# A change to a kernel

A Trainium2 kernel in raw Bass. Each change is traced through the code before it is run; then its result is given, and at the end why.

## The inputs

From the reference program:

~~~python
kernel_name = 'mk_metaformer_d1_conv_nhwc256_r4_212c16'
~~~

The reference program's inputs, by name, type and shape:

~~~text
x: float32 [8, 16, 16, 64]
L0_conv_w_in: float32 [64, 64]
L0_conv_b_in: float32 [64]
L0_conv_dw_kernel: float32 [3, 3, 1, 64]
L0_conv_dw_bias: float32 [64]
L0_conv_ln_gamma: float32 [64]
L0_conv_ln_beta: float32 [64]
L0_conv_w_off: float32 [64, 144]
L0_conv_b_off: float32 [144]
L0_conv_w_mask: float32 [64, 72]
L0_conv_b_mask: float32 [72]
L0_conv_w_out: float32 [64, 64]
L0_conv_b_out: float32 [64]
L0_ffn_Wr: float32 [64, 8]
L0_ffn_br: float32 [8]
L0_ffn_ln_g: float32 [8, 64]
L0_ffn_ln_b: float32 [8, 64]
L0_ffn_W1: float32 [8, 64, 256]
L0_ffn_b1: float32 [8, 256]
L0_ffn_W2: float32 [8, 256, 64]
L0_ffn_b2: float32 [8, 64]
~~~

## The kernel

This version passes the check below. Parts that the changes do not touch are left out, as marked.

~~~python
from contextlib import ExitStack
import concourse.bass as bass
from concourse import mybir
F32 = mybir.dt.float32
F16 = mybir.dt.float16
ALU = mybir.AluOpType
ACT = mybir.ActivationFunctionType
AX = mybir.AxisListType
P = 128
B, H, W, C = 8, 16, 16, 64
G, K2 = 8, 9
GC = C // G
Q = G // 2
S = G * K2
TILES = B * H * W // P
PAIRS = B // 2
TP = TILES // PAIRS
HW = H * W
CELLS, LOC = 4, 5
KC = H * CELLS
NV = GC * 2 * LOC
NP = Q * K2
TR = 4
NG = NP // TR
PB = 6
NBK = NP // PB
WC = 3
SC = S // WC
E, HID = 8, 256
HC = HID // P
HR = 4
DR = 3
W_SCALE = 2.0 ** 8
V_SCALE = 2.0 ** 6
Z_SCALE = 2.0 ** 8
W1_SCALE = 2.0 ** 6
X_SCALE = 2.0 ** 6
LINKS = 41
BR = 33
NR = 97
PE_AT = {"samples_t": 1, "project_out": 4, "router_t": 9, "router": 11, "experts_t": 12, "outputs_t": 28,
         "input_t": 4, "convolve": 8, "project_in": 7, "conv_t": 14, "offsets": 16,
         "expert_in": [18, 19, 20, 21, 22, 23, 24, 25] + [26, 27, 28, 29, 30, 31, 32, 33],
         "expert_out": [21, 21, 22, 23, 24, 25, 26, 27] + [30, 30, 31, 31, 32, 33, 34, 35],
         "bias_1": [3, 5, 7, 9]}
ACT_AT = {"samples_out": 2, "z_out": 10, "router_exp": 16, "zn_out": 13, "outputs_out": 27,
          "pad_image": 5, "block_diagonal": 8, "conv_gelu": 15, "tap_exp": 20, "hat_x_abs": 21, "hat_x": 21,
          "hidden": [20, 20, 21, 22, 23, 24, 25, 26] + [27, 28, 29, 30, 31, 32, 33, 34],
          "row_abs": [23, 25, 27, 30], "row_hat": [24, 26, 28, 31], "row_high": [24, 26, 29, 32],
          "w1_high": [9, 11, 13],
          "row_abs_0": [-1, -1, 4, 12], "row_hat_0": [-1, -1, 5, 13], "row_high_0": [-1, -1, 6, 14]}
DVE_AT = {"input_moments": 0, "input_norm": 2, "input_low": 4, "conv_moments": 5, "image_low": 7, "conv_norm": 8, "coordinates": 12,
          "cells": 13, "row_distance": [14, 15, 16, 17], "tap_weights": 18,
          "residual": 3, "inner_norm": 5, "zn_norm": 7, "zn_low": 9, "route": 9, "expert_weights": 11, "combine": 19,
          "row_distance_0": [-1, -1, -1, 3], "bias_1": [2, 3, 4, 6], "w1_scale": 6, "w1_low": 9}
POOL_AT = {"rstd0": 1, "rstd1": 5, "rstd2": 2, "rstd3": 4, "hat_low": [8, 9, 10, 11],
           "hat_low_0": [-1, 1, 3, 6]}
TAP_SUM_AT = [2, 3, 4, 5]
def first(i):
    return isinstance(i, int) and i == 0
def last(i):
    return isinstance(i, int) and i == PAIRS - 1
CI = {}
# ... lines 64 to 68 left out
NCONST = _at
def build(nc, x, affine, taps, biases, vectors, W1, b1, W2, b2, table, out):
    x_d = x.rearrange("b h w c -> (b h w) c").rearrange("(t p) c -> p t c", p=P)
    out_d = out.rearrange("b h w c -> (b h w) c").rearrange("(t p) c -> p t c", p=P)
    with ExitStack() as ctx:
        def sb(name, shape, dtype=F32):
            return ctx.enter_context(nc.sbuf_tensor(name, shape, dtype))
        def bank(name):
            return ctx.enter_context(nc.psum_tensor(name, [P, 512], F32))
        def sem(name):
            return ctx.enter_context(nc.semaphore(name))
        const = sb("const", [P, NCONST])
        x_tok = sb("x_tok", [P, TILES, C])
        aff = sb("aff", [C + 1, 2 * C + 3 * S + E])
        w_in_s = aff[0:C, 0:C]
# ... lines 84 to 88 left out
        w_in_high = sb("w_in_high", [P, C], F16)
        w_in_low = sb("w_in_low", [C, C], F16)
# ... lines 91 to 104 left out
        before = const[:, CI["before"][0]:CI["before"][1]]
# ... lines 106 to 110 left out
        vbase = [const[:, CI["vbase"][0] + h * S:CI["vbase"][0] + (h + 1) * S]
                 .rearrange("p (q k g) -> p q k g", q=Q, g=2) for h in range(2)]
# ... lines 113 to 120 left out
        xn = sb("xn", [P, TP, C])
# ... lines 122 to 178 left out
        ga_ps = [bank(f"ga_ps{r}") for r in range(2)]
        m_ps = [bank(f"m_ps{r}") for r in range(4)]
        s_x = sem("s_x")
        s_tab = sem("s_tab")
        s_wa = sem("s_wa")
        s_wd = sem("s_wd")
        s_set = sem("s_set")
        s_zero = sem("s_zero")
        s_full = sem("s_full")
        s_dwd = sem("s_dwd")
# ... lines 189 to 197 left out
        s_xn = sem("s_xn")
# ... lines 199 to 217 left out
        s_hat = sem("s_hat")
        s_hlo = sem("s_hlo")
        s_vlo = sem("s_vlo")
        s_ysb = sem("s_ysb")
        s_yt = sem("s_yt")
        s_oneh = sem("s_oneh")
        s_wx = sem("s_wx")
# ... lines 225 to 247 left out
        s_y_rd = sem("s_y_rd")
        s_out = sem("s_out")
        s_st_out = sem("s_st_out")
        N_X, N_TAB, N_WA, N_WD = 16, 16, 16 * 4, 16 * 4
        block = ctx.enter_context(nc.Block())
        @block.sync
        def _(sp):
            sp.dma_start(x_tok[:], x_d).then_inc(s_x, 16)
            sp.dma_start(const[:], table).then_inc(s_tab, 16)
            sp.dma_start(dw_bc.rearrange("p k c -> p (k c)"), taps.to_broadcast([P, K2 * C])).then_inc(s_wa, 16)
            sp.dma_start(aff[:], affine).then_inc(s_wa, 16)
            sp.dma_start(vec[:], vectors).then_inc(s_wa, 16)
            sp.dma_start(bias_raw[:].rearrange("o n c -> o (n c)"), biases).then_inc(s_wa, 16)
            sp.dma_start(w1_raw, W1).then_inc(s_wd, 16)
            sp.dma_start(bias_1, b1).then_inc(s_wd, 16)
            sp.dma_start(w2_s[:].rearrange("p a c -> p (a c)"), W2).then_inc(s_wd, 16)
            sp.dma_start(b2_bc[:], b2.to_broadcast([P, E * C])).then_inc(s_wd, 16)
            with sp.Fori(0, B) as b:
                sp.wait_ge(s_out, b + 1)
                sp.dma_start(out_d[:, bass.ds(2 * b, 2), :], out_s[:, bass.ds(2 * b, 2), :]).then_inc(s_st_out, 16)
            sp.wait_ge(s_st_out, 16 * B)
        @block.gpsimd
        def _(pool):
# ... lines 271 to 274 left out
            pool.memset(inside[:, :, 0:1], 0.0).then_inc(s_zero, 1)
            pool.wait_ge(s_tab, N_TAB)
            pool.wait_ge(s_var[0], 1)
            pool.tensor_tensor(ln_rstd[0][:], ln_var[0][:], mhalf, ALU.pow).then_inc(s_rstd[0], 1)
# ... lines 279 to 288 left out
            def rstd(n, count):
                pool.wait_ge(s_var[n], count)
                pool.tensor_tensor(ln_rstd[n][:], ln_var[n][:], mhalf, ALU.pow).then_inc(s_rstd[n], 1)
            def hat_low(a, t):
                pool.wait_ge(s_haty, TP * a + t + 1)
                words = hat_part[:, bass.ds(a % 2, 1), t * (S * H):(t + 1) * (S * H), :]
                pool.tensor_tensor(words[:, :, :, 0].rearrange("p o n -> p (o n)"), dv[t % DR][:].rearrange("p s y -> p (s y)"),
                                   words[:, :, :, 1].rearrange("p o n -> p (o n)"), ALU.subtract).then_inc(s_hlo, 1)
            def body(j, has_a, has_d):
                for c in range(TP * WC):
                    if c % WC == 0:
                        pool.wait_ge(s_hlo, TP * j + c // WC + 1)
                    if c == 0:
                        pool.wait_ge(s_oneh, j + 1)
                    if c >= 2 or not first(j):
                        pool.wait_ge(s_tr, j * (TP * NG) + (c - 1) * (NG // WC))
                    pool.tensor_tensor(wk[c % 2][:],
                                       hat_y[:, bass.ds(j % 2, 1), c * SC:(c + 1) * SC, :].rearrange("p o s y -> p (o s) y")
                                       .unsqueeze(3).to_broadcast([P, SC, H, CELLS]),
                                       onehot[:, bass.ds(j % 2, 1), c * SC:(c + 1) * SC, :].rearrange("p o s y -> p (o s) y")
                                       .unsqueeze(2).to_broadcast([P, SC, H, CELLS]),
                                       ALU.mult).then_inc(s_wk, 1)
                    if c == POOL_AT["rstd0"] and has_a:
                        rstd(0, j + 2)
                    if c == POOL_AT["rstd2"] and has_d:
                        rstd(2, j)
                    if c == POOL_AT["rstd1"] and has_a:
                        rstd(1, j + 2)
                    if c == POOL_AT["rstd3"] and has_d:
                        rstd(3, j)
                    for t in range(TP):
                        if first(j) and c == POOL_AT["hat_low_0"][t]:
                            hat_low(0, t)
                        if has_a and c == POOL_AT["hat_low"][t]:
                            hat_low(j + 1, t)
# ... lines 324 to 332 left out
        def _(dve):
            chain = [0, 0]
            def link(ins):
                chain[1] += 1
                ins.then_inc(s_chain, 1)
                dve.wait_ge(s_chain, chain[0] + chain[1])
            def moments(n, src, eps, read=None):
                link(dve.tensor_reduce(ln_sum[n][:], src, axis=AX.X, op=ALU.add))
                link(dve.tensor_scalar(ln_mean[n][:], ln_sum[n][:], 1.0 / C, None, ALU.mult))
# ... lines 342 to 348 left out
                link(dve.tensor_reduce(ln_ss[n][:], ln_sq[:], axis=AX.X, op=ALU.add))
                dve.tensor_scalar(ln_var[n][:], ln_ss[n][:], 1.0 / C, eps, ALU.mult, ALU.add).then_inc(s_var[n], 1)
            def normalise(n, dst, count, done):
                dve.wait_ge(s_rstd[n], count)
                dve.tensor_tensor(dst, ln_xc[n][:], ln_rstd[n][:].unsqueeze(2).to_broadcast([P, TP, C]),
                                  ALU.mult).then_inc(done, 1)
            def input_moments(a):
                link(dve.tensor_copy(x_in[:], x_tok[:, bass.ds(a * TP, TP), :]))
                moments(0, x_in[:], 1e-6)
            def input_low(a):
                dve.wait_ge(s_xhi, a + 1)
                src = m_ps[0][0:C, :].rearrange("c (i y x) -> c i y x", i=2, y=H)
                for dx in range(3):
                    lo, hi = max(0, 1 - dx), min(W, W + 1 - dx)
                    ins = dve.tensor_tensor(xpad[C:P, dx, :, 1:H + 1, lo:hi], src[:, :, :, lo + dx - 1:hi + dx - 1],
                                            xpad[0:C, dx, :, 1:H + 1, lo:hi], ALU.subtract)
                ins.then_inc(s_xpad, 1)
            def conv_moments(a):
                dve.wait_ge(s_conv, a + 1)
                moments(1, m_ps[2][:, 0:TP * C].rearrange("p (t c) -> p t c", c=C), 1e-6 * X_SCALE ** 2, (s_conv_rd, a + 1))
            def om_tile(t):
                return m_ps[2 + t // 2][:, 256 * (t % 2):256 * (t % 2) + 3 * S]
            def image_low(a):
                dve.wait_ge(s_vblk, a + 1)
                for i in range(2):
                    for g in range(2):
                        src = m_ps[3 - 3 * i][g * KC:(g + 1) * KC, 0:LOC * C].rearrange("p (l q g c) -> p g q c l", l=LOC, q=Q, g=2)
                        lo, hi = (v[g * KC:(g + 1) * KC, bass.ds(2 * a + i, 1), :, :, g, :]
                                  .rearrange("p o q c l -> p (o q) c l") for v in (v_lo, v_hi))
                        ins = dve.tensor_tensor(lo, src[:, g, :, :, :], hi, ALU.subtract)
                ins.then_inc(s_vlo, 1)
            def coordinates(a):
                dve.wait_ge(s_om, a + 1)
                for t in range(TP):
                    off = om_tile(t)[:, 0:2 * S].rearrange("p (q g k o) -> p q k g o", q=Q, g=2, k=K2)
                    dve.tensor_tensor(u[:, t, :].rearrange("p (q k g) -> p q k g", q=Q, g=2), off[:, :, :, :, 0],
                                      ubase, ALU.add)
                    dve.tensor_tensor(v[:, t, :].rearrange("p (q k g) -> p q k g", q=Q, g=2), off[:, :, :, :, 1],
                                      vbase[t % 2], ALU.add)
                    ins = dve.tensor_reduce(mx[:, t, :], om_tile(t)[:, 2 * S:3 * S].rearrange("p (g k) -> p g k", k=K2),
                                            axis=AX.X, op=ALU.max)
                link(ins)
                for t in range(TP):
                    ins = dve.tensor_tensor(es[:, t, :].rearrange("p (q k g) -> p q k g", q=Q, g=2),
                                            om_tile(t)[:, 2 * S:3 * S].rearrange("p (q g k) -> p q k g", q=Q, g=2),
                                            mx[:, t, :].rearrange("p (q g) -> p q g", g=2).unsqueeze(2)
                                            .to_broadcast([P, Q, K2, 2]), ALU.subtract)
                ins.then_inc(s_es, 1)
            def cells(a):
                uf = u[:].rearrange("p t s -> p (t s)").unsqueeze(2)
                link(dve.tensor_tensor(past[:, :, 1:CELLS], uf.to_broadcast([P, TP * S, CELLS - 1]),
                                       thr.to_broadcast([P, TP * S, CELLS - 1]), ALU.is_ge))
                if not first(a):
                    dve.wait_ge(s_wk, (a - 1) * (TP * WC))
                dve.tensor_tensor(onehot[:, bass.ds(a % 2, 1), :, :].rearrange("p o s c -> p (o s) c"), past[:, :, 0:CELLS],
                                  past[:, :, 1:CELLS + 1], ALU.subtract).then_inc(s_oneh, 1)
                link(dve.tensor_reduce(cell[:], past[:, :, 1:CELLS], axis=AX.X, op=ALU.add))
                link(dve.scalar_tensor_tensor(uloc[:], cell[:], -4.0, u[:].rearrange("p t s -> p (t s)"),
                                              ALU.mult, ALU.add))
                dve.tensor_tensor(dl[:], uloc[:].unsqueeze(2).to_broadcast([P, TP * S, LOC]),
                                  loc.to_broadcast([P, TP * S, LOC]), ALU.subtract).then_inc(s_dl, 1)
            def row_distance(a, t):
                if t >= DR or not first(a):
                    dve.wait_ge(s_hlo, TP * a + (t - DR if t >= DR else 0) + (1 if t >= DR else 0))
                dve.tensor_tensor(dv[t % DR][:], v[:, t, :].unsqueeze(2).to_broadcast([P, S, H]),
                                  pix.to_broadcast([P, S, H]), ALU.subtract).then_inc(s_dv, 1)
            def tap_weights(a):
                dve.wait_ge(s_ex, a + 1)
                exv = ex[:].rearrange("p t (q k g) -> p (t q) k g", q=Q, g=2)
                link(dve.tensor_reduce(esum[:], exv.rearrange("p q k g -> p q g k"), axis=AX.X, op=ALU.add))
                link(dve.reciprocal(rsum[:], esum[:]))
                link(dve.tensor_tensor(mask.rearrange("p (q k g) -> p q k g", k=K2, g=2), exv,
                                       rsum[:].unsqueeze(2).to_broadcast([P, TP * Q, K2, 2]), ALU.mult))
                dve.wait_ge(s_hx, a + 1)
                dve.tensor_tensor(wx[:, bass.ds(a % 2, 1), :, :].rearrange("p o n (g l) -> p (o n g) l", l=LOC),
                                  dl[:], mask.unsqueeze(2).to_broadcast([P, TP * S, LOC]),
                                  ALU.mult).then_inc(s_wx, 1)
            def weigh(j, t, n):
                dve.wait_ge(s_ga, j * (TP * NG) + t * NG + -(-(n + 1) * PB // TR))
                dve.tensor_tensor(
                    prod[t % 2][:, n * PB:(n + 1) * PB, :, :],
                    ga_ps[n % 2][:, 0:PB * NV].rearrange("p (n c l) -> p n c l", n=PB, c=GC),
                    wx[:, bass.ds(j % 2, 1), t * NP + n * PB:t * NP + (n + 1) * PB, :].rearrange("p o n l -> p (o n) l")
                    .unsqueeze(2).to_broadcast([P, PB, GC, 2 * LOC]), ALU.mult).then_inc(s_ga_rd, 1)
            def tap_sum(j, t, q):
                dve.wait_ge(s_ga_rd, j * (TP * NBK) + t * NBK + TAP_SUM_AT[q] + 1)
                if t == 0 and q == 0 and not first(j):
                    dve.wait_ge(s_sT, j)
                ins = dve.tensor_reduce(
                    samp[:, t, 2 * q:2 * q + 2, :],
                    prod[t % 2][:, q * K2:(q + 1) * K2, :, :].rearrange("p k c (g l) -> p g c k l", g=2),
                    axis=AX.XY, op=ALU.add)
                if t == TP - 1 and q == Q - 1:
                    ins.then_inc(s_samp, 1)
            def add_bias_1(q):
                n = slice(q * 512, (q + 1) * 512)
                dve.wait_ge(s_lnb_ps, q + 1)
                dve.tensor_tensor(bias_1[:, n], m_ps[1][C:C + 1, :], bias_1[:, n], ALU.add).then_inc(s_bias, 1)
            def scale_w1():
                dve.wait_ge(s_lnb_ps, HR)
# ... lines 449 to 452 left out
            def low_w1():
# ... lines 454 to 456 left out
                dve.scalar_tensor_tensor(w1_low[NR - 1:NR, :], bias_1, W1_SCALE, w1_low[C:C + 1, :],
                                         ALU.mult, ALU.subtract).then_inc(s_w1, 1)
            def residual(d, weighed=None):
                dve.wait_ge(s_proj, d + 1)
                if last(d):
# ... lines 462 to 464 left out
                dve.tensor_tensor(x2[:], m_ps[1][:, 0:TP * C].rearrange("p (t c) -> p t c", c=C),
                                  x_tok[:, bass.ds(d * TP, TP), :], ALU.add).then_inc(s_x2, 1)
                dve.wait_ge(s_x2, d + 1)
                moments(2, x2[:], 1e-5)
            def inner_norm(d):
                normalise(2, z[:], d + 1, s_z)
                dve.wait_ge(s_z, d + 1)
                moments(3, z[:], 1e-5)
            def zn_low(d):
                dve.wait_ge(s_znt, d + 1)
                dve.scalar_tensor_tensor(zn_both[C:P, :], m_ps[0][0:C, :], Z_SCALE, zn_both[0:C, :],
                                         ALU.mult, ALU.subtract).then_inc(s_znl, 1)
            def route(d):
                dve.wait_ge(s_lg, d + 1)
                dve.tensor_copy(lg[:], m_ps[1][:, 0:TP * E].rearrange("p (t e) -> p t e", e=E)).then_inc(s_lg_rd, 1)
                dve.wait_ge(s_lg_rd, d + 1)
                link(dve.tensor_reduce(lmax[:], lg[:], axis=AX.X, op=ALU.max))
                dve.tensor_tensor(le[:], lg[:], lmax[:].unsqueeze(2).to_broadcast([P, TP, E]),
                                  ALU.subtract).then_inc(s_le, 1)
                for t in range(TP):
                    other = lg[:, t, :].unsqueeze(1).to_broadcast([P, E, E])
                    own = lg[:, t, :].unsqueeze(2).to_broadcast([P, E, E])
                    dve.tensor_tensor(cmp_gt[:, t, :, :], other, own, ALU.is_gt)
                    ins = dve.tensor_tensor(cmp_eq[:, t, :, :], other, own, ALU.is_equal)
                link(ins)
                link(dve.tensor_tensor(cmp_eq[:].rearrange("p t i j -> p t (i j)"), cmp_eq[:].rearrange("p t i j -> p t (i j)"),
                                       before.unsqueeze(1).to_broadcast([P, TP, E * E]), ALU.mult))
                dve.tensor_reduce(rank[:], cmp_gt[:], axis=AX.X, op=ALU.add)
                link(dve.tensor_reduce(rank_eq[:], cmp_eq[:], axis=AX.X, op=ALU.add))
                link(dve.tensor_tensor(rank[:], rank[:], rank_eq[:], ALU.add))
                link(dve.tensor_scalar(top[:], rank[:], 2.0, None, ALU.is_lt))
            def expert_weights(d):
                dve.wait_ge(s_lx, d + 1)
                link(dve.tensor_tensor(ptop[:], lx[:], top[:], ALU.mult))
                link(dve.tensor_reduce(psm[:], ptop[:], axis=AX.X, op=ALU.add))
                link(dve.reciprocal(prs[:], psm[:]))
                link(dve.tensor_tensor(wexp[:], ptop[:], prs[:].unsqueeze(2).to_broadcast([P, TP, E]), ALU.mult))
            def combine(d, i):
                dve.wait_ge(s_yt, 2 * d + i + 1)
                for t in range(2):
                    ins = dve.tensor_tensor(yb[:, t * E:(t + 1) * E, :],
                                            m_ps[2 + t][:, :].rearrange("p (e c) -> p e c", c=C),
                                            b2_bc[:].rearrange("p (e c) -> p e c", c=C), ALU.add)
                ins.then_inc(s_y_rd, 1)
                dve.wait_ge(s_y_rd, 2 * d + i + 1)
                wv = wexp[:, 2 * i:2 * i + 2, :].rearrange("p t e -> p (t e)").unsqueeze(2)
                link(dve.tensor_tensor(yb[:], yb[:],
                                       wv.to_broadcast([P, 2 * E, C]), ALU.mult))
                link(dve.tensor_reduce(ysum[:], yb[:].rearrange("p (t e) c -> p t c e", e=E), axis=AX.X, op=ALU.add))
                dve.tensor_tensor(out_s[:, bass.ds(d * TP + 2 * i, 2), :], ysum[:], x2[:, 2 * i:2 * i + 2, :], ALU.add).then_inc(s_out, 1)
            def body(j, has_a, has_d):
                dve.wait_ge(s_wx, j + 1)
                for m in range(TP * NBK):
                    if has_a:
                        if m == DVE_AT["input_moments"]:
                            input_moments(j + 1)
                        if m == DVE_AT["input_norm"]:
                            normalise(0, xn[:], j + 2, s_xn)
                        if m == DVE_AT["input_low"]:
                            input_low(j + 1)
                        if m == DVE_AT["conv_moments"]:
                            conv_moments(j + 1)
                        if m == DVE_AT["image_low"]:
                            image_low(j + 1)
                        if m == DVE_AT["conv_norm"]:
                            normalise(1, x1n[:], j + 2, s_x1n)
                        if m == DVE_AT["coordinates"]:
                            coordinates(j + 1)
                        if m == DVE_AT["cells"]:
                            cells(j + 1)
                        for t in range(TP):
                            if m == DVE_AT["row_distance"][t]:
                                row_distance(j + 1, t)
                            if first(j) and m == DVE_AT["row_distance_0"][t]:
                                row_distance(0, t)
                        if m == DVE_AT["tap_weights"]:
                            tap_weights(j + 1)
                    if has_d:
                        if m == DVE_AT["residual"]:
                            residual(j - 1, j * (TP * NBK) + m)
                        if m == DVE_AT["inner_norm"]:
                            inner_norm(j - 1)
                        if m == DVE_AT["zn_norm"]:
                            normalise(3, zn[:], j, s_zn)
                        if m == DVE_AT["zn_low"]:
                            zn_low(j - 1)
                        if m == DVE_AT["route"]:
                            route(j - 1)
                        if m == DVE_AT["expert_weights"]:
                            expert_weights(j - 1)
                        if m == DVE_AT["combine"]:
                            combine(j - 1, 0)
                    if first(j):
                        for q in range(HR):
                            if m == DVE_AT["bias_1"][q]:
                                add_bias_1(q)
                        if m == DVE_AT["w1_scale"]:
                            scale_w1()
                        if m == DVE_AT["w1_low"]:
                            low_w1()
                    weigh(j, m // NBK, m % NBK)
                    for q in range(Q):
                        if m % NBK == TAP_SUM_AT[q]:
                            tap_sum(j, m // NBK, q)
                if has_d:
                    combine(j - 1, 1)
            dve.wait_ge(s_x, N_X)
            input_moments(0)
            dve.wait_ge(s_tab, N_TAB)
            dve.wait_ge(s_wa, N_WA)
            dve.tensor_scalar(dw_h, dw_bc, X_SCALE, None, ALU.mult)
            dve.tensor_scalar(w_in_s, w_in_s, V_SCALE, None, ALU.mult)
            dve.tensor_scalar(bias_raw[:, 0, :], bias_raw[:, 0, :], X_SCALE, None, ALU.mult)
            link(dve.tensor_scalar(bias_raw[:, 1, :], bias_raw[:, 1, :], V_SCALE, None, ALU.mult))
            for half in range(2):
                rows = slice(half * C, (half + 1) * C)
                dve.tensor_tensor(dw_high[rows, :, :], ident[rows, rows].unsqueeze(1).to_broadcast([C, K2, C]),
                                  dw_h[rows, :, :], ALU.mult)
                dve.tensor_copy(w_in_high[rows, :], w_in_s)
            dve.wait_ge(s_zero, 1)
            link(dve.tensor_copy(bias[0:1, :, :], bias_raw[:]))
            dve.tensor_tensor(dw_l[0:C, :, :], ident[0:C, 0:C].unsqueeze(1).to_broadcast([C, K2, C]),
                              dw_h[0:C, :, :], ALU.mult)
            dve.tensor_tensor(w_in_low[:], w_in_s, w_in_high[0:C, :], ALU.subtract)
            link(dve.tensor_tensor(bias[BR - 1:BR, :, :], bias_raw[:], bias[0:1, :, :], ALU.subtract))
            dve.tensor_tensor(dw_low[:], dw_l[0:C, :, :], dw_high[0:C, :, :], ALU.subtract).then_inc(s_dwd, 1)
            normalise(0, xn[:], 1, s_xn)
            input_low(0)
            conv_moments(0)
            dve.wait_ge(s_zero, 2)
            image_low(0)
            normalise(1, x1n[:], 1, s_x1n)
            coordinates(0)
            row_distance(0, 0)
            cells(0)
            row_distance(0, 1)
            tap_weights(0)
            row_distance(0, 2)
            body(0, True, False)
            before_loop, chain[1] = chain[1], 0
            with dve.Fori(1, PAIRS - 1) as j:
                chain[0] = (j - 1) * LINKS + before_loop
# ... lines 607 to 613 left out
            zn_low(PAIRS - 1)
            route(PAIRS - 1)
            expert_weights(PAIRS - 1)
            combine(PAIRS - 1, 0)
            combine(PAIRS - 1, 1)
        @block.scalar
        def _(act):
            act.wait_ge(s_zero, 1)
            act.wait_ge(s_wa, N_WA)
            def pad_image(a):
                act.wait_ge(s_xnT, a + 1)
                if not first(a):
                    act.wait_ge(s_vps, a)
                    act.wait_ge(s_conv, a)
                src = m_ps[0][0:C, :].rearrange("c (i y x) -> c i y x", i=2, y=H)
                for dx in range(3):
                    lo, hi = max(0, 1 - dx), min(W, W + 1 - dx)
                    ins = act.copy(xpad[0:C, dx, :, 1:H + 1, lo:hi], src[:, :, :, lo + dx - 1:hi + dx - 1])
                ins.then_inc(s_xhi, 1)
            def block_diagonal(a):
                act.wait_ge(s_vps, a + 1)
                for i in range(2):
                    for g in range(2):
                        src = m_ps[3 - 3 * i][g * KC:(g + 1) * KC, 0:LOC * C].rearrange("p (l q g c) -> p g q c l", l=LOC, q=Q, g=2)
                        ins = act.copy(v_hi[g * KC:(g + 1) * KC, bass.ds(2 * a + i, 1), :, :, g, :]
                                       .rearrange("p o q c l -> p (o q) c l"), src[:, g, :, :, :])
                ins.then_inc(s_vblk, 1)
            def conv_gelu(a):
                act.wait_ge(s_x1nT, a + 1)
                act.activation(x1_t[0:C, :], m_ps[0][0:C, :], ACT.Gelu, bias=bet, scale=gam).then_inc(s_x1t, 1)
            def tap_exp(a):
                act.wait_ge(s_es, a + 1)
                act.activation(ex[:], es[:], ACT.Exp).then_inc(s_ex, 1)
            def hat_x_abs(a):
                act.wait_ge(s_dl, a + 1)
                act.activation(dl[:], dl[:], ACT.Abs).then_inc(s_absl, 1)
            def hat_x(a):
                act.wait_ge(s_absl, a + 1)
                act.activation(dl[:], dl[:], ACT.Relu, bias=1.0 / (W_SCALE * V_SCALE), scale=-1.0 / (W_SCALE * V_SCALE)).then_inc(s_hx, 1)
            def row_abs(a, t):
                act.wait_ge(s_dv, a * TP + t + 1)
                act.activation(dv[t % DR][:], dv[t % DR][:], ACT.Abs).then_inc(s_absv, 1)
            def row_hat(a, t):
                act.wait_ge(s_absv, a * TP + t + 1)
                act.activation(dv[t % DR][:], dv[t % DR][:], ACT.Relu, bias=W_SCALE, scale=-W_SCALE).then_inc(s_hat, 1)
            def row_high(a, t):
                act.wait_ge(s_hat, a * TP + t + 1)
                if t == 0 and not first(a):
                    act.wait_ge(s_wk, (a - 1) * (TP * WC))
                act.copy(hat_part[:, bass.ds(a % 2, 1), t * (S * H):(t + 1) * (S * H), 1].rearrange("p o n -> p (o n)"),
                         dv[t % DR][:].rearrange("p s y -> p (s y)")).then_inc(s_haty, 1)
            def samples_out(d):
                act.wait_ge(s_sT, d + 1)
                act.copy(samp_t[0:C, :], m_ps[1][0:C, :]).then_inc(s_st, 1)
            def z_out(d):
                act.wait_ge(s_zT, d + 1)
                act.copy(z_t[0:C, :], m_ps[1][0:C, :]).then_inc(s_zt, 1)
            def zn_out(d):
                act.wait_ge(s_znT, d + 1)
                act.activation(zn_high[0:C, :], m_ps[0][0:C, :], ACT.Copy, scale=Z_SCALE)
                act.activation(zn_both[0:C, :], m_ps[0][0:C, :], ACT.Copy, scale=Z_SCALE).then_inc(s_znt, 1)
            def router_exp(d):
                act.wait_ge(s_le, d + 1)
                act.activation(lx[:], le[:], ACT.Exp).then_inc(s_lx, 1)
            def hidden(d, n):
                act.wait_ge(s_h, d * (2 * E) + n + 1)
                if n >= HR or last(d):
                    act.wait_ge(s_y_mm, d * (2 * E) + n - HR + 1)
                act.activation(h_t[n % HR][:].rearrange("p a n -> p (a n)"), m_ps[n % 2][:, :], ACT.Gelu,
                               scale=1.0 / (W1_SCALE * Z_SCALE)).then_inc(s_ht, 1)
            def high_w1(n):
                if n < 2:
                    act.wait_ge(s_w1s, 1)
                    act.copy(w1_high[n * C:(n + 1) * C, :], w1_raw).then_inc(s_w1h, 1)
                else:
                    act.wait_ge(s_bias, HR)
                    act.activation(w1_low[C:C + 1, :], bias_1, ACT.Copy, scale=W1_SCALE).then_inc(s_w1h, 1)
            def outputs_out(d, i):
                act.wait_ge(s_y_mm, d * (2 * E) + (i + 1) * E)
                if i == 1 or last(d):
                    act.wait_ge(s_yt, 2 * d + i)
                for b in range(2):
                    ins = act.copy(y_sb[:, 2 * b:2 * b + 2, :].rearrange("p e n -> p (e n)"), m_ps[2 + b][:, :])
                ins.then_inc(s_ysb, 1)
            def body(j, has_a, has_d):
                for n in range(TP * NG):
                    act.wait_ge(s_tr, j * (TP * NG) + n + 1)
                    if n >= 3 or not first(j):
                        act.wait_ge(s_ga, j * (TP * NG) + n - 2)
                    act.copy(wk_t[n % 3][:], tr_ps[n % 2][:, :].rearrange("p (n m) -> p n m", n=TR)).then_inc(s_wkt, 1)
                    if has_d:
                        if n == ACT_AT["samples_out"]:
                            samples_out(j - 1)
                        if n == ACT_AT["z_out"]:
                            z_out(j - 1)
                        if n == ACT_AT["router_exp"]:
                            router_exp(j - 1)
                        if n == ACT_AT["zn_out"]:
                            zn_out(j - 1)
                    if has_a:
                        if n == ACT_AT["pad_image"]:
                            pad_image(j + 1)
                        if n == ACT_AT["block_diagonal"]:
                            block_diagonal(j + 1)
                        if n == ACT_AT["conv_gelu"]:
                            conv_gelu(j + 1)
                        if n == ACT_AT["tap_exp"]:
                            tap_exp(j + 1)
                        if n == ACT_AT["hat_x_abs"]:
                            hat_x_abs(j + 1)
                        if n == ACT_AT["hat_x"]:
                            hat_x(j + 1)
                        for t in range(TP):
                            if first(j) and n == ACT_AT["row_abs_0"][t]:
                                row_abs(0, t)
                            if first(j) and n == ACT_AT["row_hat_0"][t]:
                                row_hat(0, t)
                            if first(j) and n == ACT_AT["row_high_0"][t]:
                                row_high(0, t)
                            if n == ACT_AT["row_abs"][t]:
                                row_abs(j + 1, t)
                            if n == ACT_AT["row_hat"][t]:
                                row_hat(j + 1, t)
                            if n == ACT_AT["row_high"][t]:
                                row_high(j + 1, t)
                    if first(j):
                        for i in range(3):
                            if n == ACT_AT["w1_high"][i]:
                                high_w1(i)
                    if has_d:
                        for unit in range(2 * E):
                            if n == ACT_AT["hidden"][unit]:
                                hidden(j - 1, unit)
                        if n == ACT_AT["outputs_out"]:
                            outputs_out(j - 1, 0)
                if has_d:
                    outputs_out(j - 1, 1)
            pad_image(0)
            act.wait_ge(s_zero, 2)
            block_diagonal(0)
            conv_gelu(0)
            tap_exp(0)
            row_abs(0, 0)
            row_hat(0, 0)
            row_high(0, 0)
            hat_x_abs(0)
            hat_x(0)
            row_abs(0, 1)
            row_hat(0, 1)
# ... lines 763 to 777 left out
        def _(pe):
            pe.wait_ge(s_tab, N_TAB)
            pe.wait_ge(s_wa, N_WA)
            pe.wait_ge(s_dwd, 1)
            def transposes(src, dst):
                for t in range(TP):
                    if t == 0:
                        ins = pe.transpose(dst[:, 0:P], src[:, 0:2, :].rearrange("p t c -> p (t c)"), ident)
                    else:
                        ins = pe.transpose(dst[0:C, t * P:(t + 1) * P], src[:, t, :], ident)
                return ins
            def input_t(a):
                pe.wait_ge(s_xn, a + 1)
                transposes(xn, m_ps[0]).then_inc(s_xnT, 1)
            def convolve(a):
                pe.wait_ge(s_xpad, a + 1)
                for t in range(TP):
                    y0 = (t % 2) * (H // 2)
                    acc = m_ps[2][:, t * C:(t + 1) * C]
                    for k in range(K2):
                        dy, dx = k // 3, k % 3
                        px = xpad[:, dx, t // 2, y0 + dy:y0 + dy + H // 2, :].rearrange("c y x -> c (y x)")
                        pe.matmul(acc, px, dw_high[:, k, :], start=(k == 0), stop=False)
                        pe.matmul(acc, px[0:C, :], dw_low[:, k, :], start=False, stop=False)
                    ins = pe.matmul(acc, ones[:], bias[:, 0, :], start=False, stop=True)
                ins.then_inc(s_conv, 1)
            def project_in(a):
                pe.wait_ge(s_xpad, a + 1)
                for i in range(2):
                    for l in range(LOC):
                        px = xpad[:, min(l, 1), i, 1:H + 1, :].rearrange("c y x -> c (y x)")[:, max(l - 1, 0)::CELLS]
                        there = (ones[:, 0:KC] if l else inside[:].rearrange("r y x -> r (y x)"))
                        for g in range(2):
                            acc = m_ps[3 - 3 * i][g * KC:(g + 1) * KC, l * C:(l + 1) * C]
                            pe.matmul(acc, px, w_in_high[:], start=True, stop=False)
                            pe.matmul(acc, px[0:C, :], w_in_low[:], start=False, stop=False)
                            ins = pe.matmul(acc, there, bias[:, 1, :], start=False, stop=True)
                ins.then_inc(s_vps, 1)
            def conv_t(a, d=None):
                if d is not None:
                    pe.wait_ge(s_znl, d + 1)
                pe.wait_ge(s_x1n, a + 1)
                pe.wait_ge(s_vlo, a + 1)
                transposes(x1n, m_ps[0]).then_inc(s_x1nT, 1)
# ... lines 822 to 884 left out
            def expert_in(d, n):
                if n == 0:
                    pe.wait_ge(s_znl, d + 1)
                if n == 1:
                    pe.wait_ge(s_lg_rd, d + 1)
                if n >= 2:
                    pe.wait_ge(s_ht, d * (2 * E) + n - 1)
                i, e = n // E, n % E
                for a in range(HC):
                    c0 = e * HID + a * P
                    pe.matmul(m_ps[n % 2][:, a * 2 * P:(a + 1) * 2 * P], w1_high[:, c0:c0 + P],
                              zn_both[:, i * 2 * P:(i + 1) * 2 * P], start=True, stop=False)
                    ins = pe.matmul(m_ps[n % 2][:, a * 2 * P:(a + 1) * 2 * P], w1_low[:, c0:c0 + P],
                                    zn_high[:, i * 2 * P:(i + 1) * 2 * P], start=False, stop=True)
                ins.then_inc(s_h, 1)
            def expert_out(d, n, last_es):
                i, e = n // E, n % E
                pe.wait_ge(s_ht, d * (2 * E) + n + 1)
                if n == 0:
                    pe.wait_ge(s_es, last_es)
                if n == E:
                    pe.wait_ge(s_y_rd, 2 * d + 1)
                rows, c0 = (e % 2) * C, (e // 2 % 2) * 2 * P
                for a in range(HC):
                    ins = pe.matmul(m_ps[2 + e // 4][rows:rows + C, c0:c0 + 2 * P], w2_s[:, e * HC + a, :],
                                    h_t[n % HR][:, a, :], start=(a == 0), stop=(a == HC - 1))
                ins.then_inc(s_y_mm, 1)
            def outputs_t(d, i):
                pe.wait_ge(s_ysb, 2 * d + i + 1)
                for t in range(2):
                    for e in range(E // 2):
                        ins = pe.transpose(m_ps[2 + t][:, e * P:(e + 1) * P], y_sb[:, e, t * P:(t + 1) * P], ident)
                ins.then_inc(s_yt, 1)
            def body(j, has_a, has_d):
                for n in range(TP * NG):
                    transpose_weights(j, n)
                    if n > 0:
                        gather(j, n - 1)
                    elif not first(j):
                        gather(j - 1, TP * NG - 1)
                    if has_d:
                        if n == PE_AT["samples_t"]:
                            samples_t(j - 1)
                        if n == PE_AT["project_out"]:
                            project_out(j - 1)
                        if n == PE_AT["router_t"]:
                            router_t(j - 1)
                        if n == PE_AT["router"]:
                            router(j - 1)
                        if n == PE_AT["experts_t"]:
                            experts_t(j - 1, j + 2 if has_a else PAIRS)
                    if first(j):
                        for q in range(HR):
                            if n == PE_AT["bias_1"][q]:
                                bias_product(q)
                    if has_a:
                        if n == PE_AT["input_t"]:
                            input_t(j + 1)
                        if n == PE_AT["convolve"]:
                            convolve(j + 1)
                        if n == PE_AT["project_in"]:
                            project_in(j + 1)
                        if n == PE_AT["conv_t"]:
                            conv_t(j + 1, j - 1 if has_d else None)
                        if n == PE_AT["offsets"]:
                            offsets(j + 1)
                    if has_d:
                        for unit in range(2 * E):
                            if n == PE_AT["expert_in"][unit]:
                                expert_in(j - 1, unit)
                            if n == PE_AT["expert_out"][unit]:
                                expert_out(j - 1, unit, j + 2 if has_a else PAIRS)
                        if n == PE_AT["outputs_t"]:
                            outputs_t(j - 1, 0)
                if has_d:
                    outputs_t(j - 1, 1)
            input_t(0)
            convolve(0)
            project_in(0)
            conv_t(0)
            pe.wait_ge(s_zero, 2)
# ... lines 966 to 1022 left out
def kernel(**inputs):
# ... lines 1024 to 1029 left out
    for name, a in layout(inputs).items():
        a = _np.ascontiguousarray(a)
        arrays[f"in_{name}"] = a
        args.append(nc.dram_tensor(f"in_{name}", a.shape, _mybir.dt.from_np(a.dtype), kind="ExternalInput").ap())
    args.append(nc.dram_tensor("out_dram", (B, H, W, C), F32, kind="ExternalOutput").ap())
# ... lines 1035 to 1038 left out
~~~

## The check

Each version is built for the chip and then run in the instruction-level simulator with its race detector on. The run must end, and the outputs must be finite and agree with the reference within bounds. A version can fail by a data race, a semaphore race, a deadlock, NaN or inf, wrong values, a read of memory that it has not written, or a refusal by the build. The simulator fills memory that was never written with NaN and refuses most reads of bytes that still belong to an earlier tile. The race detector takes semaphore waits and drains, with what follows from them, as order. Queue order serves between TensorE's matmuls and transposes, except in the row-tile case below; on another engine it does not order a compute instruction's write after an earlier compute instruction's read, whatever the distance. It also counts as data races, when nothing orders them, two engines on one PSUM bank and 32-partition quadrant, reads included; two matmuls from different row tiles of one tiling mode into one bank and quadrant; and two Pool instructions in which different Q7 cores both read or both write the same 16 partitions, the cores being counted from each operand's start partition. A wait on an engine's compute instruction covers its earlier compute instructions. Most reads of SBUF or PSUM bytes last written under another tensor's name are refused, padding included.

## Change 1, to the kernel above

~~~diff
--- before.py
+++ after.py
@@ -38,20 +38,20 @@
 LINKS = 41
 BR = 33
 NR = 97
-PE_AT = {"samples_t": 1, "project_out": 4, "router_t": 9, "router": 11, "experts_t": 12, "outputs_t": 28,
+PE_AT = {"samples_t": 1, "project_out": 4, "router_t": 9, "router": 11, "experts_t": 12, "outputs_t": [28, 35],
          "input_t": 4, "convolve": 8, "project_in": 7, "conv_t": 14, "offsets": 16,
          "expert_in": [18, 19, 20, 21, 22, 23, 24, 25] + [26, 27, 28, 29, 30, 31, 32, 33],
          "expert_out": [21, 21, 22, 23, 24, 25, 26, 27] + [30, 30, 31, 31, 32, 33, 34, 35],
          "bias_1": [3, 5, 7, 9]}
-ACT_AT = {"samples_out": 2, "z_out": 10, "router_exp": 16, "zn_out": 13, "outputs_out": 27,
+ACT_AT = {"samples_out": 2, "z_out": 10, "router_exp": 16, "zn_out": 13, "outputs_out": [27, 35],
           "pad_image": 5, "block_diagonal": 8, "conv_gelu": 15, "tap_exp": 20, "hat_x_abs": 21, "hat_x": 21,
           "hidden": [20, 20, 21, 22, 23, 24, 25, 26] + [27, 28, 29, 30, 31, 32, 33, 34],
           "row_abs": [23, 25, 27, 30], "row_hat": [24, 26, 28, 31], "row_high": [24, 26, 29, 32],
           "w1_high": [9, 11, 13],
           "row_abs_0": [-1, -1, 4, 12], "row_hat_0": [-1, -1, 5, 13], "row_high_0": [-1, -1, 6, 14]}
 DVE_AT = {"input_moments": 0, "input_norm": 2, "input_low": 4, "conv_moments": 5, "image_low": 7, "conv_norm": 8, "coordinates": 12,
-          "cells": 13, "row_distance": [14, 15, 16, 17], "tap_weights": 18,
-          "residual": 3, "inner_norm": 5, "zn_norm": 7, "zn_low": 9, "route": 9, "expert_weights": 11, "combine": 19,
+          "one_hots": 13, "distances": 14, "row_distance": [14, 15, 16, 17], "tap_weights": 18,
+          "residual": 3, "inner_norm": 5, "zn_norm": 7, "zn_low": 9, "route": 9, "expert_weights": 11, "outputs_in": [19, 23], "combine": [20, 23],
           "row_distance_0": [-1, -1, -1, 3], "bias_1": [2, 3, 4, 6], "w1_scale": 6, "w1_low": 9}
 POOL_AT = {"rstd0": 1, "rstd1": 5, "rstd2": 2, "rstd3": 4, "hat_low": [8, 9, 10, 11],
            "hat_low_0": [-1, 1, 3, 6]}
@@ -179,6 +179,7 @@
         ga_ps = [bank(f"ga_ps{r}") for r in range(2)]
         m_ps = [bank(f"m_ps{r}") for r in range(4)]
         s_x = sem("s_x")
+        s_x_rest = sem("s_x_rest")
         s_tab = sem("s_tab")
         s_wa = sem("s_wa")
         s_wd = sem("s_wd")
@@ -218,6 +219,7 @@
         s_hat = sem("s_hat")
         s_hlo = sem("s_hlo")
         s_vlo = sem("s_vlo")
+        s_win = sem("s_win")
         s_ysb = sem("s_ysb")
         s_yt = sem("s_yt")
         s_oneh = sem("s_oneh")
@@ -252,12 +254,13 @@
         block = ctx.enter_context(nc.Block())
         @block.sync
         def _(sp):
-            sp.dma_start(x_tok[:], x_d).then_inc(s_x, 16)
+            sp.dma_start(x_tok[:, 0:TP, :], x_d[:, 0:TP, :]).then_inc(s_x, 16)
             sp.dma_start(const[:], table).then_inc(s_tab, 16)
             sp.dma_start(dw_bc.rearrange("p k c -> p (k c)"), taps.to_broadcast([P, K2 * C])).then_inc(s_wa, 16)
             sp.dma_start(aff[:], affine).then_inc(s_wa, 16)
             sp.dma_start(vec[:], vectors).then_inc(s_wa, 16)
             sp.dma_start(bias_raw[:].rearrange("o n c -> o (n c)"), biases).then_inc(s_wa, 16)
+            sp.dma_start(x_tok[:, TP:TILES, :], x_d[:, TP:TILES, :]).then_inc(s_x_rest, 16)
             sp.dma_start(w1_raw, W1).then_inc(s_wd, 16)
             sp.dma_start(bias_1, b1).then_inc(s_wd, 16)
             sp.dma_start(w2_s[:].rearrange("p a c -> p (a c)"), W2).then_inc(s_wd, 16)
@@ -381,10 +384,15 @@
                 dve.wait_ge(s_om, a + 1)
                 for t in range(TP):
                     off = om_tile(t)[:, 0:2 * S].rearrange("p (q g k o) -> p q k g o", q=Q, g=2, k=K2)
+                    ins = dve.tensor_tensor(v[:, t, :].rearrange("p (q k g) -> p q k g", q=Q, g=2), off[:, :, :, :, 1],
+                                            vbase[t % 2], ALU.add)
+                if first(a):
+                    link(ins)
+                    row_distance(a, 0)
+                for t in range(TP):
+                    off = om_tile(t)[:, 0:2 * S].rearrange("p (q g k o) -> p q k g o", q=Q, g=2, k=K2)
                     dve.tensor_tensor(u[:, t, :].rearrange("p (q k g) -> p q k g", q=Q, g=2), off[:, :, :, :, 0],
                                       ubase, ALU.add)
-                    dve.tensor_tensor(v[:, t, :].rearrange("p (q k g) -> p q k g", q=Q, g=2), off[:, :, :, :, 1],
-                                      vbase[t % 2], ALU.add)
                     ins = dve.tensor_reduce(mx[:, t, :], om_tile(t)[:, 2 * S:3 * S].rearrange("p (g k) -> p g k", k=K2),
                                             axis=AX.X, op=ALU.max)
                 link(ins)
@@ -394,7 +402,7 @@
                                             mx[:, t, :].rearrange("p (q g) -> p q g", g=2).unsqueeze(2)
                                             .to_broadcast([P, Q, K2, 2]), ALU.subtract)
                 ins.then_inc(s_es, 1)
-            def cells(a):
+            def one_hots(a):
                 uf = u[:].rearrange("p t s -> p (t s)").unsqueeze(2)
                 link(dve.tensor_tensor(past[:, :, 1:CELLS], uf.to_broadcast([P, TP * S, CELLS - 1]),
                                        thr.to_broadcast([P, TP * S, CELLS - 1]), ALU.is_ge))
@@ -402,6 +410,7 @@
                     dve.wait_ge(s_wk, (a - 1) * (TP * WC))
                 dve.tensor_tensor(onehot[:, bass.ds(a % 2, 1), :, :].rearrange("p o s c -> p (o s) c"), past[:, :, 0:CELLS],
                                   past[:, :, 1:CELLS + 1], ALU.subtract).then_inc(s_oneh, 1)
+            def distances(a):
                 link(dve.tensor_reduce(cell[:], past[:, :, 1:CELLS], axis=AX.X, op=ALU.add))
                 link(dve.scalar_tensor_tensor(uloc[:], cell[:], -4.0, u[:].rearrange("p t s -> p (t s)"),
                                               ALU.mult, ALU.add))
@@ -499,13 +508,14 @@
                 link(dve.tensor_reduce(psm[:], ptop[:], axis=AX.X, op=ALU.add))
                 link(dve.reciprocal(prs[:], psm[:]))
                 link(dve.tensor_tensor(wexp[:], ptop[:], prs[:].unsqueeze(2).to_broadcast([P, TP, E]), ALU.mult))
-            def combine(d, i):
+            def outputs_in(d, i):
                 dve.wait_ge(s_yt, 2 * d + i + 1)
                 for t in range(2):
                     ins = dve.tensor_tensor(yb[:, t * E:(t + 1) * E, :],
                                             m_ps[2 + t][:, :].rearrange("p (e c) -> p e c", c=C),
                                             b2_bc[:].rearrange("p (e c) -> p e c", c=C), ALU.add)
                 ins.then_inc(s_y_rd, 1)
+            def combine(d, i):
                 dve.wait_ge(s_y_rd, 2 * d + i + 1)
                 wv = wexp[:, 2 * i:2 * i + 2, :].rearrange("p t e -> p (t e)").unsqueeze(2)
                 link(dve.tensor_tensor(yb[:], yb[:],
@@ -530,8 +540,10 @@
                             normalise(1, x1n[:], j + 2, s_x1n)
                         if m == DVE_AT["coordinates"]:
                             coordinates(j + 1)
-                        if m == DVE_AT["cells"]:
-                            cells(j + 1)
+                        if m == DVE_AT["one_hots"]:
+                            one_hots(j + 1)
+                        if m == DVE_AT["distances"]:
+                            distances(j + 1)
                         for t in range(TP):
                             if m == DVE_AT["row_distance"][t]:
                                 row_distance(j + 1, t)
@@ -552,7 +564,9 @@
                             route(j - 1)
                         if m == DVE_AT["expert_weights"]:
                             expert_weights(j - 1)
-                        if m == DVE_AT["combine"]:
+                        if m == DVE_AT["outputs_in"][0]:
+                            outputs_in(j - 1, 0)
+                        if m == DVE_AT["combine"][0]:
                             combine(j - 1, 0)
                     if first(j):
                         for q in range(HR):
@@ -566,40 +580,42 @@
                     for q in range(Q):
                         if m % NBK == TAP_SUM_AT[q]:
                             tap_sum(j, m // NBK, q)
-                if has_d:
-                    combine(j - 1, 1)
+                    if has_d and m == DVE_AT["outputs_in"][1]:
+                        outputs_in(j - 1, 1)
+                    if has_d and m == DVE_AT["combine"][1]:
+                        combine(j - 1, 1)
             dve.wait_ge(s_x, N_X)
             input_moments(0)
             dve.wait_ge(s_tab, N_TAB)
             dve.wait_ge(s_wa, N_WA)
             dve.tensor_scalar(dw_h, dw_bc, X_SCALE, None, ALU.mult)
-            dve.tensor_scalar(w_in_s, w_in_s, V_SCALE, None, ALU.mult)
             dve.tensor_scalar(bias_raw[:, 0, :], bias_raw[:, 0, :], X_SCALE, None, ALU.mult)
             link(dve.tensor_scalar(bias_raw[:, 1, :], bias_raw[:, 1, :], V_SCALE, None, ALU.mult))
             for half in range(2):
                 rows = slice(half * C, (half + 1) * C)
                 dve.tensor_tensor(dw_high[rows, :, :], ident[rows, rows].unsqueeze(1).to_broadcast([C, K2, C]),
                                   dw_h[rows, :, :], ALU.mult)
-                dve.tensor_copy(w_in_high[rows, :], w_in_s)
             dve.wait_ge(s_zero, 1)
             link(dve.tensor_copy(bias[0:1, :, :], bias_raw[:]))
             dve.tensor_tensor(dw_l[0:C, :, :], ident[0:C, 0:C].unsqueeze(1).to_broadcast([C, K2, C]),
                               dw_h[0:C, :, :], ALU.mult)
-            dve.tensor_tensor(w_in_low[:], w_in_s, w_in_high[0:C, :], ALU.subtract)
+            normalise(0, xn[:], 1, s_xn)
+            dve.wait_ge(s_win, 1)
+            dve.scalar_tensor_tensor(w_in_low[:], w_in_s, V_SCALE, w_in_high[0:C, :], ALU.mult, ALU.subtract)
             link(dve.tensor_tensor(bias[BR - 1:BR, :, :], bias_raw[:], bias[0:1, :, :], ALU.subtract))
             dve.tensor_tensor(dw_low[:], dw_l[0:C, :, :], dw_high[0:C, :, :], ALU.subtract).then_inc(s_dwd, 1)
-            normalise(0, xn[:], 1, s_xn)
             input_low(0)
             conv_moments(0)
             dve.wait_ge(s_zero, 2)
             image_low(0)
             normalise(1, x1n[:], 1, s_x1n)
             coordinates(0)
-            row_distance(0, 0)
-            cells(0)
+            one_hots(0)
+            distances(0)
             row_distance(0, 1)
             tap_weights(0)
             row_distance(0, 2)
+            dve.wait_ge(s_x_rest, N_X)
             body(0, True, False)
             before_loop, chain[1] = chain[1], 0
             with dve.Fori(1, PAIRS - 1) as j:
@@ -614,12 +630,16 @@
             zn_low(PAIRS - 1)
             route(PAIRS - 1)
             expert_weights(PAIRS - 1)
-            combine(PAIRS - 1, 0)
-            combine(PAIRS - 1, 1)
+            for i in range(2):
+                outputs_in(PAIRS - 1, i)
+                combine(PAIRS - 1, i)
         @block.scalar
         def _(act):
+            act.wait_ge(s_wa, N_WA)
+            for half in range(2):
+                ins = act.activation(w_in_high[half * C:(half + 1) * C, :], w_in_s, ACT.Copy, scale=V_SCALE)
+            ins.then_inc(s_win, 1)
             act.wait_ge(s_zero, 1)
-            act.wait_ge(s_wa, N_WA)
             def pad_image(a):
                 act.wait_ge(s_xnT, a + 1)
                 if not first(a):
@@ -744,18 +764,17 @@
                         for unit in range(2 * E):
                             if n == ACT_AT["hidden"][unit]:
                                 hidden(j - 1, unit)
-                        if n == ACT_AT["outputs_out"]:
-                            outputs_out(j - 1, 0)
-                if has_d:
-                    outputs_out(j - 1, 1)
+                        for i in range(2):
+                            if n == ACT_AT["outputs_out"][i]:
+                                outputs_out(j - 1, i)
             pad_image(0)
             act.wait_ge(s_zero, 2)
             block_diagonal(0)
             conv_gelu(0)
-            tap_exp(0)
             row_abs(0, 0)
             row_hat(0, 0)
             row_high(0, 0)
+            tap_exp(0)
             hat_x_abs(0)
             hat_x(0)
             row_abs(0, 1)
@@ -778,7 +797,6 @@
         def _(pe):
             pe.wait_ge(s_tab, N_TAB)
             pe.wait_ge(s_wa, N_WA)
-            pe.wait_ge(s_dwd, 1)
             def transposes(src, dst):
                 for t in range(TP):
                     if t == 0:
@@ -954,11 +972,11 @@
                                 expert_in(j - 1, unit)
                             if n == PE_AT["expert_out"][unit]:
                                 expert_out(j - 1, unit, j + 2 if has_a else PAIRS)
-                        if n == PE_AT["outputs_t"]:
-                            outputs_t(j - 1, 0)
-                if has_d:
-                    outputs_t(j - 1, 1)
+                        for i in range(2):
+                            if n == PE_AT["outputs_t"][i]:
+                                outputs_t(j - 1, i)
             input_t(0)
+            pe.wait_ge(s_dwd, 1)
             convolve(0)
             project_in(0)
             conv_t(0)
~~~

### Trace

1. Hunks in order.
- `PE_AT`/`ACT_AT`: `outputs_t` and `outputs_out` become two-entry lists. `DVE_AT`: `cells` becomes `one_hots` 13 and `distances` 14, and `combine` becomes `outputs_in` [19, 23] and `combine` [20, 23].
- New semaphores `s_x_rest`, `s_win`.
- Sync: `x_tok` is loaded as tiles 0..3 (`s_x`) and 4..15 (`s_x_rest`).
- `coordinates`: the `v` adds come first; for a = 0 there is a link and `row_distance(0, 0)`; then `u` and `mx`.
- `cells` split; `combine` split; `body` calls changed.
- DVE prologue: in-place scale of `w_in_s` and copies to `w_in_high` removed; `normalise(0)` moved up; `w_in_low` by scalar_tensor_tensor; wait on `s_x_rest`.
- ACT: writes `w_in_high` first; `tap_exp(0)` after `row_high(0, 0)`; `outputs_out` in the n loop.
- PE: the `s_dwd` wait moves behind `input_t(0)`; `outputs_t` in the n loop.

2. Sizes. TILES = 16, TP = 4, PAIRS = 4, NP = 36, NG = 9, NBK = 6. PE and ACT loop n = 0..35, DVE m = 0..23.

3. Does `LINKS = 41` still count the loop's links? `coordinates` adds a link only under `first(a)`. In the loop a = j+1 is symbolic, and in body(0) a = 1, so both skip it. The `cells` halves keep 1 + 2 links, and `combine` keeps 2 per call. The extra link for a = 0 enters `chain[1]` before `before_loop` is taken. The removed prologue lines carried no link. Count intact.

4. Split input. `input_moments(0)` reads tiles 0..3 after `dve.wait_ge(s_x, N_X)`. The next printed reader is `input_moments(1)` at m = 0 of body(0), tiles 4..7, and `dve.wait_ge(s_x_rest, N_X)` stands just before that body. The DMA adds exactly 16 on its own semaphore, so the value is the full completion. `residual` is also on DVE and later. Range 4:16 matches on both sides, and the bytes are disjoint from those being read.

5. `w_in_high`. ACT waits `s_wa` for 64, the sum of four DMAs, so `aff` has landed. It writes rows 0..63 and 64..127 from partitions 0..63; `high_w1(1)` uses the same start shift. fp32 to fp16 in SBUF with Copy and a scale is a legal ACTIVATE. `s_win` rides on the second, and covers the first. DVE waits `s_win` 1 before `w_in_low`.
- Value: `w_in_s * V_SCALE - w_in_high`, equal to the old value, since `w_in_s` is no longer scaled. No printed reader of `w_in_s` expects the scaled form.
- PE reads both in `project_in(0)`, after `pe.wait_ge(s_dwd, 1)`. That increment follows DVE's `s_win` wait and the `w_in_low` write. Ordered.

6. DVE prologue neighbours. The Trainium skill's Vector page says that the drain does not make a same-engine read after write safe, so each is checked. `dw_h` and `bias_raw` are written, then linked. `dw_high` and `bias[0:1]` are followed by the link on the bias copy. `dw_l` is written after it, and the link on `bias[BR - 1:BR]` covers `dw_l` before `dw_low` reads it. `normalise(0)` waits `s_rstd[0]` 1; Pool raises it after `s_var[0]`, whose instruction covers `ln_xc`. Its only write is `xn`.

7. Startup cycle? PE `input_t(0)` needs `s_tab` and `s_wa` (for `ident` and more) and `s_xn` 1. DVE gives `s_xn` needing only Pool, whose memset and `s_tab` waits depend on nobody here. DVE then waits `s_win`, which ACT gives straight after the DMAs. `s_dwd` follows, PE proceeds; ACT `pad_image(0)` still waits `s_zero` 1 and `s_xnT` 1. `input_t(0)` is the first printed writer of `m_ps[0]`. No cycle, no bank neighbour.

8. `coordinates(0)`. `v` for t = 0..3 is written; `link(ins)` waits on the last, covering all. `row_distance(0, 0)` reads `v[:, 0, :]`, takes no `s_hlo` wait and writes fresh `dv[0]`; it is defined later in the function but called after. Then `u`, `mx`, link, `es`. The later explicit `row_distance(0, 0)` is removed, so `s_dv` goes 1, 2, 3 as before. The `om_tile` reads all precede `s_es`, so `expert_out`'s `s_es` wait still covers banks 2 and 3.
- For a = 1 at m = 12: `row_distance(0, 3)` read `v` at m = 3, and many link waits lie between. For later a, the last `v` read is at m = 17 of the previous body, and `input_moments` at m = 0 links in between. The write-after-read is closed.

9. ACT reorder. `row_abs(0, 0)` wants `s_dv` 1, given before `s_es`; `tap_exp(0)` then wants `s_es` 1, on which DVE depends on nobody new. DVE's `tap_weights(0)` waits `s_ex` and `s_hx`, both before ACT's `row_abs(0, 1)`. `row_high(0, 0)` takes no `s_wk` wait. `dv[0]` is next written by `row_distance(0, 3)`, behind `s_hlo` 1.

10. `distances` at m = 14: could ACT n = 21 (`hat_x_abs`, wants `s_dl`) starve it? DVE must first finish `weigh` 13: t = 2, n = 1, `s_ga` 18 + 3 = 21 within the trip, i.e. gather 20, issued at PE n = 21. Gather's waits are left out; its data comes from ACT's copy n = 20, already made. Before it PE runs n = 20 with `expert_in` unit 2, wanting hidden 0, given by ACT at n = 20 behind `tap_exp`, whose `s_es` comes at m = 12. `weigh` 11 needs `s_ga` 18, gather 17 at PE n = 18. So m = 14 is reached without ACT n = 21's later work. No cycle.
- Data: `past` is linked in `one_hots`. `distances` reads it; its next writer is the next `one_hots`, after the `cell` link. The one-hot read of `past` is covered by that link too. `dl`'s old reader at m = 18 of the last trip has later links.

11. `combine` split. `outputs_in(d, 0)` stays at m = 19, so the `s_y_rd` that PE's `expert_out` unit 8 wants comes at the same place. `combine(d, 0)` at m = 20 waits `s_y_rd` 2d+1; between stands only `weigh` 19, which does not touch `yb`, and `tap_sum` does not fire at 19 % 6 = 1. `yb` is rewritten by `outputs_in(d, 1)` after the linked reduce. `ysum`: the final add of half 0 reads it unlinked, and half 1's multiply link covers that before the new reduce.

12. Second halves. n = 35 is the last trip; ACT's call comes after hidden 15 (n = 34), PE's after `expert_out` 15 (n = 35). DVE's m = 23 calls follow `tap_sum`. The instruction order equals the former one after the loop, with `s_yt` 2d+2 still raised by PE without need of later DVE work. The epilogue calls both halves in turn, as before.

13. Left out: bodies of `moments`, `gather`, `transpose_weights`, `residual` in part, and the aliases behind `mask`, `dw_h`, `w1_raw`. The riskiest new access is PE's read of ACT-written `w_in_high`, closed by `dve.wait_ge(s_win, 1)` ahead of the `s_dwd` increment. No fault was found, so the forecast is a pass.

Verdict before the run: it passes the check (chance of passing: 88 in 100).

### Result

The version passed the check.

## Why change 1 passed

A near version failed with a semaphore race:

~~~text
SemaphoreRace: DVE (I-492) waits for semaphore $100 s_x >= 16, which can be met by SP (I-52) (incremented it to 16) and also by SP (I-58) (incremented it to 32): on hardware the wait may pass after either.
~~~

From that version to this one:

~~~diff
--- before.py
+++ after.py
@@ -180,4 +180,5 @@
         m_ps = [bank(f"m_ps{r}") for r in range(4)]
         s_x = sem("s_x")
+        s_x_rest = sem("s_x_rest")
         s_tab = sem("s_tab")
         s_wa = sem("s_wa")
@@ -250,5 +251,5 @@
         s_out = sem("s_out")
         s_st_out = sem("s_st_out")
-        N_X, N_TAB, N_WA, N_WD = 32, 16, 16 * 4, 16 * 4
+        N_X, N_TAB, N_WA, N_WD = 16, 16, 16 * 4, 16 * 4
         block = ctx.enter_context(nc.Block())
         @block.sync
@@ -260,5 +261,5 @@
             sp.dma_start(vec[:], vectors).then_inc(s_wa, 16)
             sp.dma_start(bias_raw[:].rearrange("o n c -> o (n c)"), biases).then_inc(s_wa, 16)
-            sp.dma_start(x_tok[:, TP:TILES, :], x_d[:, TP:TILES, :]).then_inc(s_x, 16)
+            sp.dma_start(x_tok[:, TP:TILES, :], x_d[:, TP:TILES, :]).then_inc(s_x_rest, 16)
             sp.dma_start(w1_raw, W1).then_inc(s_wd, 16)
             sp.dma_start(bias_1, b1).then_inc(s_wd, 16)
@@ -584,5 +585,5 @@
                     if has_d and m == DVE_AT["combine"][1]:
                         combine(j - 1, 1)
-            dve.wait_ge(s_x, N_X // 2)
+            dve.wait_ge(s_x, N_X)
             input_moments(0)
             dve.wait_ge(s_tab, N_TAB)
@@ -615,5 +616,5 @@
             tap_weights(0)
             row_distance(0, 2)
-            dve.wait_ge(s_x, N_X)
+            dve.wait_ge(s_x_rest, N_X)
             body(0, True, False)
             before_loop, chain[1] = chain[1], 0
~~~

The easiest place to break is the split load of `x_tok`. Two sync DMAs now fill it, and `input_moments(0)` reads only tiles 0 to 3. The line that keeps this right is `sp.dma_start(x_tok[:, TP:TILES, :], x_d[:, TP:TILES, :]).then_inc(s_x_rest, 16)`. The first DMA is then the only one that raises `s_x`, so `dve.wait_ge(s_x, N_X)` with `N_X` = 16 means that the first piece has landed. `dve.wait_ge(s_x_rest, N_X)` stands before `body(0, True, False)`, whose first step reads tiles 4 to 7.

The near version raised `s_x` from both DMAs and waited for `N_X // 2` = 16. Its message says that this wait can be met by SP (I-52) and also by SP (I-58), likely the first and second `x_tok` loads. The rule comes from the message, and the Trainium skill's DMA page supports it: completion is not FIFO per issuing engine, each participating SDMA engine adds its own +1, and two DMAs in flight on one semaphore can fill each other's count. The second load's increments could thus help release the read of tiles 0 to 3 before they had landed. That stale read on a chip was not run.

The trace in hindsight. The forecast was right. Step 4 decided it: the 16 is counted on a semaphore of its own, so it is the full completion, and both waits precede the first printed reads. The recount agrees: `LINKS` gets 1 + 2 links from the split and 2 per `combine`; `weigh` 13 needs `s_ga` 18 + 3 = 21, and `weigh` 11 needs 9 + 9 = 18. Step 13 called the read of `w_in_high` the riskiest access; the near run shows that the split load was a real hazard as well. Step 10 rested on left-out waits in `gather` and `transpose_weights`, and step 13 left the aliases open. The pass settles these for the check only, not for a chip.

To carry over. When one DMA load is split so that a reader can start after the first piece, check that each piece raises its own semaphore, or that the later piece's increment is ordered after the reader's wait or after the first piece's increment, because a partial count on a shared one can otherwise be met by either piece.
